# A change to a kernel

A Trainium2 kernel in raw Bass. Each change is traced through the code before it is run; then its result is given, and at the end why.

## The inputs

From the reference program:

~~~python
kernel_name = 'mk_cond_resid_d2_seqx_r2_319e91'
~~~

The reference program's inputs, by name, type and shape:

~~~text
x: float32 [8, 512, 2048]
itok_B_6_15: int32 [8]
itok_B_0_23: int32 [8]
L0_cond_base_weight: float32 [2048, 2048]
L0_cond_base_bias: float32 [2048]
L0_cond_lora_A_w: float32 [32, 16, 2048]
L0_cond_lora_B_w: float32 [32, 2048, 16]
L1_cond_W: float32 [2048, 2048]
L1_cond_b: float32 [2048]
L1_cond_lora_As: float32 [32, 2048, 16]
L1_cond_lora_Bs: float32 [32, 16, 2048]
~~~

## The kernel

This version passes the check below. Parts that the changes do not touch are left out, as marked.

~~~python
import concourse.bass as bass
from concourse import mybir
from contextlib import ExitStack
P = 128
PRODUCTS = (
    ("M5", ((0, 0), (0, 1)), +1, ((1, 1),), 0, (((0, 0), -1), ((0, 1), +1))),
    ("M3", ((0, 0),), 0, ((0, 1), (1, 1)), -1, (((0, 1), +1), ((1, 1), +1))),
    ("M2", ((1, 0), (1, 1)), +1, ((0, 0),), 0, (((1, 0), +1), ((1, 1), -1))),
    ("M4", ((1, 1),), 0, ((1, 0), (0, 0)), -1, (((0, 0), +1), ((1, 0), +1))),
    ("M1", ((0, 0), (1, 1)), +1, ((0, 0), (1, 1)), +1, (((0, 0), +1), ((1, 1), +1))),
    ("M7", ((0, 1), (1, 1)), -1, ((1, 0), (1, 1)), +1, (((0, 0), +1),)),
    ("M6", ((1, 0), (0, 0)), -1, ((0, 0), (0, 1)), +1, (((1, 1), +1),)),
)
NPROD = len(PRODUCTS)
M5, M3, M2, M4, M1, M7, M6 = range(NPROD)
UP = {M3: (1, 0, +1), M4: (0, 1, +1), M7: (0, 2, -1), M6: (1, 2, +1)}
UP_AFTER = {M3: (5, 6, 7, 8, 12, 13, 14, 15), M7: (4, 5, 6, 7, 12, 13, 14, 15)}
B_SPLIT_AT = {M3: (2, 3, 6, 7, 10, 11, 13, 14), M7: (1, 2, 5, 6, 9, 10, 13, 14)}
B_LOAD_AT = {M3: (-4, -3, -2, -1, 3, 4, 7, 8), M7: (-4, -3, -2, -1, 2, 3, 6, 7)}
for late, early in ((M4, M3), (M6, M7)):
    for table in (UP_AFTER, B_SPLIT_AT, B_LOAD_AT):
        table[late] = table[early]
DOWN = {M5: (1, 0), M3: (1, 1), M2: (0, 0), M4: (0, 1)}
DOWN_ORDER = (M5, M3, M2, M4)
# ... lines 25 to 27 left out
def two_layer_lora_kernel(nc, x_t, ids0, ids1, w0_t, w1_t, bias0, bias1,
# ... lines 29 to 34 left out
    MT = w0_t.shape[0]
    DIM = KT * P
    SLOTS, RANK, _ = lora_b0.shape
    MH = MT // 2
# ... lines 39 to 44 left out
    STEPS = MH * 2
# ... lines 46 to 50 left out
    BANKS = 4
    B_PLACES = 4
    assert KT == MT and MH == 8 and KH == 8 and BATCH * RANK == P and R2 == 32 and TT == 4
# ... lines 54 to 56 left out
    NG = NQ * STEPS
    GROUPS = KT // 4
    PAIRS = [(2 * mp + mm, h) for mp in range(MH // 2) for h in range(2) for mm in range(2)]
    FOURS = [(4 * mq + mm, h) for mq in range(MH // 4) for h in range(2) for mm in range(4)]
# ... lines 61 to 67 left out
    UPD_BASE = [MH * sum(N_UPD[:i]) for i in range(NPROD)]
    UPD_PASS = MH * sum(N_UPD)
# ... lines 70 to 80 left out
    def evict_at(q, m):
        ups = q % NPROD in (M4, M3) and q // NPROD >= PRE
        return 1 + (UP_AFTER[q % NPROD][m] if ups else finished(q, m))
    def evictions(g):
        q, j = divmod(g, STEPS)
        out = []
        for late in (1, 0):
            if 0 <= q - late < NQ:
                out += [(q - late, m) for m in range(MH) if evict_at(q - late, m) == j + late * STEPS]
        return out
    UPS = [i for i in range(NPROD) if i in UP]
    def b_unit(q, m):
        pl, i = divmod(q, NPROD)
        return ((pl - PRE) * len(UPS) + UPS.index(i)) * MH + m
    def b_units_at(g, table):
        out = []
        for q in (g // STEPS, g // STEPS + 1):
            if PRE * NPROD <= q < NQ and q % NPROD in UP:
                out += [(q, m) for m in range(MH) if q * STEPS + table[q % NPROD][m] == g]
# ... lines 100 to 105 left out
    def x_tiles_at(g, at, first=None):
        out = []
        for k in range(KH):
            for q in (g // STEPS - 1, g // STEPS):
                if 0 <= q < NQ - 1 and q * STEPS + (first if first and q == 0 else at)[k] == g:
# ... lines 111 to 117 left out
    def is_sum_w(g):
        return len(PRODUCTS[(g // STEPS) % NPROD][1]) == 2
# ... lines 120 to 134 left out
    PARTS_AT = {g: [n for n, p in enumerate(PARTS) if p[2] == g] for g in range(-1, STEPS)}
# ... lines 136 to 138 left out
    def parts_split(g):
        return [n for n in range(2, NPART) if PART_G_AT[n] == g + 1]
# ... lines 141 to 150 left out
    with ctx:
# ... lines 152 to 336 left out
        def stores(b, pl):
            return sum(MH // 2 if by_columns(p, b) else MH for p in range(pl))
# ... lines 339 to 354 left out
        U_DIAG_AT = {(0, M5, 10): (0, 1), (0, M3, 1): (0, 0), (0, M6, 3): (1, 1), (1, M2, 2): (1, 0)}
        def bank_of(q, m):
            return acc[m % 2 if q == 0 else (q * MH + m) % BANKS]
        def wa_count(s):
            return (s // RAW - STEPS // RAW + 1) * 16
        def second_no(s):
            return SUM_STEPS[s] - STEPS
        def wb_count(s):
            return (second_no(s) // RAW2 + 1) * 16
        def slot_free_step(n):
            q, k = divmod(n, KH)
            return q * STEPS + freed(q, k // KS) + 1
# ... lines 367 to 380 left out
        A_SPLIT_IN = {M5: 1, M3: 2, M2: 3, M6: 4}
        def is_late(pl, i):
            return pl < PRE and i == M2 or pl == 0 and i == M5
        def a_unit_at(g):
            q, j = divmod(g, STEPS)
            pl, i = divmod(q, NPROD)
            if i in A_SPLIT_IN and j == (A_SPLIT_LATE if is_late(pl, i) else A_SPLIT_AT) and pl * 4 + A_SPLIT_IN[i] < NPL * 4:
                return pl * 4 + A_SPLIT_IN[i]
            return None
        P_LOAD_AT = {M3: (2, 3, 4, 10), M4: (2, 8, 15, 22)}
        P_ADD_AT = {M3: (4, 7, 10, 14), M4: (5, 11, 18, 25)}
        P_STORE_AT = {i: tuple(at + 1 for at in ats) for i, ats in P_ADD_AT.items()}
        def quarters_at(g, table):
            out = []
            for q in (g // STEPS - 1, g // STEPS):
                pl, i = divmod(q, NPROD)
                if 0 <= pl < PRE and i in table:
                    out += [(pl * 2 + 1 - DOWN[i][0], e) for e, at in enumerate(table[i]) if q * STEPS + at == g]
# ... lines 399 to 409 left out
        C_ADD = [((1, 1), M5, tuple(range(8, 16))), ((0, 1), M3, tuple(range(0, 16, 2))),
                 ((0, 0), M2, tuple(range(1, 16, 2))), ((1, 0), M6, tuple(range(1, 9)))], [
                 ((0, 1), M3, tuple(range(0, 16, 2))), ((1, 1), M2, tuple(range(1, 16, 2))),
                 ((0, 0), M4, tuple(range(0, 8))), ((1, 0), M6, tuple(range(1, 9)))]
        C_TURN_AT = ((M7, 2), (M6, 11))
        def scale_at(g):
            q, j = divmod(g, STEPS)
# ... lines 417 to 426 left out
        def _(sp):
# ... lines 428 to 441 left out
            def load_w(s):
                q, j = divmod(s, STEPS)
# ... lines 444 to 447 left out
                if q == M3:
                    n = PART_OF[m // 2, h]
                    sp.wait_ge(part_stored[n % PRAW], (n // PRAW + 1) * 16)
                if s == M2 * STEPS:
                    for i_v in range(PRAW):
                        sp.wait_ge(part_stored[i_v], NPART // PRAW * 16)
                if pl == PRE and j == 0 and i in (M5, M2):
# ... lines 455 to 459 left out
                sp.dma_start(w_raw[:, r, :], w_t[oh * MH + m, :, col:col + SW]).then_inc(wa_loaded[r], 16)
# ... lines 461 to 537 left out
            def store(q, m):
                pl, i = divmod(q, NPROD)
                for u, (blk, _) in enumerate(PRODUCTS[i][5]):
                    if FINAL[blk] == (i, u):
# ... lines 542 to 544 left out
                        if pl < PRE:
# ... lines 546 to 549 left out
                            o, row = (2 * pl + th) * TT, (oh * MH + m) * P
# ... lines 551 to 555 left out
                            sp.dma_start(wc_t[o:o + TT, :, row:(oh * MH + m + 1) * P].rearrange("o p n -> p o n"), src
                                         ).then_inc(out_stored[b], 16)
                        else:
                            sp.dma_start(out_t[2 * (pl - PRE) + th, oh * MH + m, :, :], c_out[:, b, m, :]
# ... lines 560 to 583 left out
            for g in range(NG):
                q, j = divmod(g, STEPS)
# ... lines 586 to 591 left out
                if STEPS <= s < NG:
# ... lines 593 to 624 left out
                if q == M3 and j < 2:
# ... lines 626 to 628 left out
                if q == M3 and j == AG_STORE_AT:
# ... lines 630 to 632 left out
                if q == M3 and j in X_BY_A1_LO + X_BY_A1_TWICE:
# ... lines 634 to 637 left out
                if pl + 1 < NPL and i in (M7, M6) and j == 2:
                    sp.wait_ge(x_summed, n_sums(q) + KH)
                    if pl < PRE:
                        sp.wait_ge(c_scaled, (pl * 4 + (2 if i == M7 else 3)) * KH)
                if pl + 1 < NPL and i == M7 and j >= 2 and (j % 2 == 0 or j == 15):
                    load_x(pl + 1, 1, 1, (j - 1) // 2)
                if pl + 1 < NPL and i == M6:
                    for n in range(2 * KH):
                        if j == 2 + n * 14 // 16:
                            load_x(pl + 1, 0, 1 - n // KH, n % KH)
                if pl > 0 and i == M3 and j == 0:
                    sp.wait_ge(c_scaled, min(pl, PRE) * 2 * KT)
                if pl > 0 and i == M3 and j % 2 == 0:
                    load_x(pl, 1, 0, j // 2)
                for b in b_units_at(g, B_LOAD_AT):
                    load_b(*b)
                for lead in (32, 4):
                    v = a_unit_at(g + lead)
                    if v is not None and lead == (32 if v % 4 == 0 else 4):
                        if v < PRE * 4:
                            load_a_pre(v)
                        elif v % 2 == 0:
                            load_a(v // 2)
                for e in quarters_at(g, P_STORE_AT):
                    store_p(*e)
                for e in quarters_at(g, P_LOAD_AT):
                    load_q(*e)
                if g >= 2:
                    for qq, m in evictions(g - 2):
                        store(qq, m)
            for g in range(NG, NG + 4):
                for qq, m in evictions(g - 2):
                    store(qq, m)
            for qq, m in evictions(NG + 2):
                store(qq, m)
            for b in range(4):
                sp.wait_ge(out_stored[b], stores(b, NPL) * 16)
        @block.gpsimd
        def _(pool):
            nc.gpsimd.memset(ident[:, :], 1.0).then_inc(ident_made, 1)
            pool.wait_ge(ident_made, 1)
            nc.gpsimd.affine_select(ident[:, :], ident[:, :], [[-1, P]], ALU.is_equal, 0.0,
                                    base=0, channel_multiplier=1).then_inc(ident_made, 1)
            nc.gpsimd.iota(lane[:, :], [[0, 2]], base=0, channel_multiplier=1).then_inc(lane_made, 1)
            nc.gpsimd.memset(ids_spread[:, :], float(RANK)).then_inc(ids_spread_made, 1)
            pool.wait_ge(ids_spread_made, 1)
            nc.gpsimd.affine_select(ids_spread[:, :], ids_spread[:, :], [[1, P]], ALU.is_ge, 0.0,
                                    base=0, channel_multiplier=-RANK).then_inc(ids_spread_made, 1)
            pool.wait_ge(ids_spread_made, 2)
            nc.gpsimd.affine_select(ids_spread[:, :], ids_spread[:, :], [[-1, P]], ALU.is_ge, 0.0,
                                    base=RANK - 1, channel_multiplier=RANK).then_inc(ids_spread_made, 1)
            nc.gpsimd.memset(mask[:, :], 2.0).then_inc(mask_made, 1)
            pool.wait_ge(mask_made, 1)
            nc.gpsimd.affine_select(mask[:, :], mask[:, :], [[-RANK, BATCH], [0, RANK]], ALU.is_ge, 0.0,
                                    base=0, channel_multiplier=1).then_inc(mask_made, 1)
            pool.wait_ge(mask_made, 2)
            nc.gpsimd.affine_select(mask[:, :], mask[:, :], [[RANK, BATCH], [0, RANK]], ALU.is_ge, 0.0,
                                    base=RANK - 1, channel_multiplier=-1).then_inc(mask_made, 1)
            def gather_rows(layer, rows, table, landed):
                pool.wait_ge(gather_made, 1)
                nc.gpsimd.indirect_dma_start(rows[:, :], None, table.rearrange("s r n -> (s r) n"),
                                             bass.IndirectOffsetOnAxis(ap=gather[:, layer:layer + 1], axis=0)
                                             ).then_inc(landed, 16)
            pool.wait_ge(a1_loaded, BATCH * 16)
            gather_rows(0, b0_rows, lora_b0, b0_loaded)
            for s in range(2, STEPS):
                (n0, n1), mm = sum_parts(s), s % 2
                pool.wait_ge(part_copied, 2 * n1 + mm + 1)
                if s >= RAW:
# ... lines 707 to 713 stand in the diff
                for n in range(GROUPS) if th == 0 else ():
                    pool.wait_ge(gp_done, NPART)
                    part = slice(4 * n, 4 * n + 4)
                    nc.gpsimd.tensor_tensor(a1_twice[:, part, :, :], f(a1_hi[:, part, :, :]), f(a1_lo[:, part, :, :]),
                                            ALU.add).then_inc(a1_summed, 1)
                    pool.wait_ge(a1_summed, 2 * n + 1)
                    nc.gpsimd.tensor_tensor(a1_twice[:, part, :, :], a1_twice[:, part, :, :], a1_twice[:, part, :, :],
                                            ALU.add).then_inc(a1_summed, 1)
                for m in range(KH):
                    pool.wait_ge(c_updated, upd_count(M5, m, th))
                    pool.wait_ge(x_loaded[th], KH * 16)
                    pool.wait_ge(u_diag_added, u_diag_count(0, th))
                    nc.gpsimd.tensor_tensor(c_of(0, th, m), c_of(0, th, m), x_of(0, th, m),
                                            ALU.add).then_inc(resid_added, 1)
            for s in range(STEPS, NG):
                sign = PRODUCTS[s // STEPS % NPROD][2]
                if is_sum_w(s):
                    r, n = s % RAW, second_no(s)
                    pool.wait_ge(wa_loaded[r], wa_count(s))
                    pool.wait_ge(wb_loaded[n % RAW2], wb_count(s))
                    nc.gpsimd.tensor_tensor(w_raw[:, r, :], w_raw[:, r, :], w_second[:, n % RAW2, :],
                                            ALU.add if sign > 0 else ALU.subtract).then_inc(w_summed, 1)
        @block.scalar
        def _(act_e):
            def copy_part(n, mm):
                act_e.wait_ge(part_filled, 2 * n + mm + 1)
                if n >= PRAW and mm == 0:
                    pair, mg, _ = PARTS[n - PRAW]
                    act_e.wait_ge(part_stored[n % PRAW], n // PRAW * 16)
                    act_e.wait_ge(vp_lo_ready, n - PRAW + 1)
                    if pair < 4:
                        act_e.wait_ge(w_summed, 4 * pair + 2 * (mg % 2) + 2)
                nc.scalar.activation(v_part[:, n % PRAW, mm, :], part_bank[mm][:, :], ACT.Copy).then_inc(part_copied, 1)
            def split_part_hi(n):
                act_e.wait_ge(part_copied, 2 * n + 2)
                if n >= 2:
                    act_e.wait_ge(gp_done, n - 1)
                nc.scalar.activation(flat(vp_hi[:, n % 2, :, :]), flat(v_part[:, n % PRAW, :, :]),
                                     ACT.Copy).then_inc(vp_hi_ready, 1)
            def copy_part_g(n):
                pair = PART_ENDS[n]
                act_e.wait_ge(gp_done, n + 1)
                nc.scalar.activation(g_row[pair // 2][:, pair % 2 * 2 * P:(pair % 2 + 1) * 2 * P], part_g[:, 0:2 * P],
                                     ACT.Copy, scale=2.0).then_inc(gp_copied, 1)
            def w_split_hi(s):
                r = s % RAW
                if is_sum_w(s):
                    act_e.wait_ge(w_summed, SUM_STEPS[s + 1])
                else:
                    act_e.wait_ge(wa_loaded[r], wa_count(s))
                if s >= RING:
                    act_e.wait_ge(step_done, s - RING + 1)
                nc.scalar.activation(flat(w_hi[:, s % RING, :, :]), w_raw[:, r, :], ACT.Copy).then_inc(w_hi_ready, 1)
            def x_split_hi(q, k):
                n = q * KH + k
                if n >= XRING:
                    act_e.wait_ge(step_done, slot_free_step(n - XRING))
                if len(PRODUCTS[q % NPROD][3]) == 2:
                    ns = n_sums(q) + k
                    act_e.wait_ge(x_summed, ns + 1)
                    src = shaped(q // NPROD, x_sum[x_bank(ns)][:, :])
                else:
                    if q == 0:
                        act_e.wait_ge(x_first[k // 2], 16)
                    else:
                        wait_x(act_e, q, 0)
                    src = x_tile(q, 0, k)
                nc.scalar.activation(shaped(q // NPROD, xop_hi[:, n % XRING, :]), src, ACT.Copy).then_inc(x_hi_ready, 1)
            def a_split_hi(v):
                act_e.wait_ge(down_done, v)
                if v < PRE * 4:
                    if v % 2 == 0:
                        act_e.wait_ge(a_pre_summed, v // 2 + 1)
                    else:
                        act_e.wait_ge(a_pre_loaded, a_pre_count(v))
                    nc.scalar.activation(a_split[:, :, :, :].rearrange("p k c n -> p (k c n)"), b_half0[:, :],
                                         ACT.Copy).then_inc(a_hi_ready, 1)
                    return
                w = v - PRE * 4
                act_e.wait_ge(a_loaded, (w // 2 + 1) * 32)
                if w % 2 == 0:
                    act_e.wait_ge(a_summed, w // 2 + 1)
                for which in range(2):
                    nc.scalar.activation(a_split[:, :, :, which * RANK:(which + 1) * RANK], a_copies(v, which),
                                         ACT.Copy).then_inc(a_hi_ready, 1)
# ... lines 799 to 805 left out
            def h_split_hi(pl, th):
                u = h_unit(pl, th)
                act_e.wait_ge(down_done, u * 2 + 2)
                if pl > PRE:
                    act_e.wait_ge(up_done, b_unit((pl - 1) * NPROD + (M7 if th == 0 else M6), MH - 1) + 1)
                else:
                    act_e.wait_ge(h_bias_loaded, 48)
                    act_e.wait_ge(c_turned, PRE * 2)
                b = 2 * (pl - PRE) + th
                nc.scalar.activation(h_split[:, th, :], h_acc[:, :], ACT.Identity,
                                     bias=h_bias[:, b:b + 1]).then_inc(h_hi_ready, 1)
            def load_second(s):
                if not (STEPS <= s < NG and is_sum_w(s)):
                    return
                q, j = divmod(s, STEPS)
                pl, i = divmod(q, NPROD)
                m, h = order(q)[j]
                oh, dh = PRODUCTS[i][1][1]
                n = second_no(s)
                if s == M2 * STEPS:
                    for i_v in range(PRAW):
                        act_e.wait_ge(part_stored[i_v], NPART // PRAW * 16)
                if pl == PRE and j == 0 and i in (M5, M2):
                    for b in range(4):
                        act_e.wait_ge(out_stored[b], stores(b, PRE if i == M2 else 1) * 16)
                if n >= RAW2:
                    act_e.wait_ge(w_summed, STEPS + n - RAW2 + 1)
                else:
                    act_e.wait_ge(g_turned, GROUPS)
                col = (dh * KH + h * KS) * P
                act_e.dma_start(w_second[:, n % RAW2, :], w_source(pl)[oh * MH + m, :, col:col + SW]
                                ).then_inc(wb_loaded[n % RAW2], 16)
            for l, ids_d in enumerate((ids0, ids1)):
                act_e.dma_start(ids[0:1, l, :], ids_d.rearrange("(o n) -> o n", o=1)).then_inc(ids_loaded, 16)
            for l, ids_d in enumerate((ids0, ids1)):
                act_e.dma_start(ids_col[:, l:l + 1], ids_d.rearrange("(b o) -> b o", o=1)).then_inc(ids_col_loaded, 16)
            act_e.wait_ge(ident_made, 2)
            nc.scalar.activation(h_bias[:, :], ident[:, 0:BATCH], ACT.Copy, scale=0.0).then_inc(h_bias_zero, 1)
            act_e.wait_ge(ids_loaded, 32)
            for b in range(BATCH // 2):
                slot = act_e.value_load(ids[0:1, 1, b:b + 1], min_val=0, max_val=SLOTS - 1)
                act_e.dma_start(a1_raw[:, b, :, :], lora_a1[bass.ds(slot, 1), :, :]
                                .rearrange("o p (k r) -> (o p) k r", r=RANK)).then_inc(a1_loaded, 16)
            def split_a1_hi(mg):
                part = slice(mg * KS, (mg + 1) * KS)
                act_e.wait_ge(a1_loaded, BATCH * 16)
                nc.scalar.activation(a1_hi[:, part, :, :], a1_raw[:, :, part, :].rearrange("p b k r -> p k b r"),
                                     ACT.Copy).then_inc(a1_hi_ready, 1)
            w_split_hi(0)
            for k in range(KS):
                x_split_hi(0, k)
            w_split_hi(1)
            for n in PARTS_AT[-1]:
                split_part_hi(n)
            n0, n1 = PARTS_AT[0]
            for mm in range(2):
                copy_part(n0, mm)
                split_a1_hi(A1_ORDER[mm])
            for mm in range(2):
                copy_part(n1, mm)
            for mg in A1_ORDER[2:]:
                split_a1_hi(mg)
            for n in PARTS_AT[0]:
                split_part_hi(n)
            for n in PARTS_AT[1]:
                for mm in range(2):
                    copy_part(n, mm)
            for g in range(NG):
                q, j = divmod(g, STEPS)
                pl, i = divmod(q, NPROD)
                if g + 2 < NG:
                    w_split_hi(g + 2)
# ... lines 878 to 883 stand in the diff
                for n in PART_ENDS:
                    if PART_G_AT[n] == g:
                        copy_part_g(n)
                for n in parts_split(g)[1:] if g > 1 else []:
                    split_part_hi(n)
                for n in PARTS_AT.get(g, []) if g > 1 else []:
                    for mm in range(2):
                        copy_part(n, mm)
                if g == 2:
                    act_e.wait_ge(t_copied, 4)
                    act_e.wait_ge(bias_loaded, 32)
                    nc.scalar.activation(b0t_hi[:, :, 0:P], b0t_raw[:, :, :], ACT.Copy).then_inc(b0t_hi_ready, 1)
                    nc.scalar.activation(b0t_hi[:, :, P:], bias[:, 0, :].rearrange("p (k o) -> p k o", o=1)
                                         .broadcast_to([P, KT, 2]), ACT.Copy).then_inc(b0t_hi_ready, 1)
                if g == 3:
                    act_e.wait_ge(a_pre_summed, 1)
                    a_split_hi(0)
                    act_e.wait_ge(b1_loaded, 16)
                    act_e.wait_ge(b0t_stored, 16)
                    act_e.wait_ge(b0t_lo_ready, 2)
                    nc.scalar.activation(b1_hi[:, :], b1_rows[:, :], ACT.Copy).then_inc(b1_hi_ready, 1)
                if g == 4:
                    act_e.wait_ge(e_masked, 1)
                    nc.scalar.activation(e_hi[:, :], e_bd[:, :], ACT.Copy).then_inc(e_hi_ready, 1)
                for b in b_units_at(g, B_SPLIT_AT):
                    b_split_hi(*b)
                for qq, k in x_tiles_at(g, X_HI_AT, X_SPLIT_FIRST):
# ... lines 911 to 918 stand in the diff
                dve.wait_ge(t_filled, n + 1)
                nc.vector.tensor_copy(dst, t_bank[n % TBANKS][:, :]).then_inc(t_copied, 1)
            def split_part_lo(n):
                dve.wait_ge(vp_hi_ready, n + 1)
                nc.vector.tensor_tensor(flat(vp_lo[:, n % 2, :, :]), flat(v_part[:, n % PRAW, :, :]),
                                        f(flat(vp_hi[:, n % 2, :, :])), ALU.subtract).then_inc(vp_lo_ready, 1)
            def w_split_lo(s):
                dve.wait_ge(w_hi_ready, s + 1)
                nc.vector.tensor_tensor(flat(w_lo[:, s % RING, :, :]), w_raw[:, s % RAW, :],
                                        f(flat(w_hi[:, s % RING, :, :])), ALU.subtract).then_inc(w_lo_ready, 1)
            def x_add(q, k):
                if len(PRODUCTS[q % NPROD][3]) == 2:
                    sign = PRODUCTS[q % NPROD][4]
                    for which in range(2):
                        wait_x(dve, q, which)
                    ns = n_sums(q) + k
                    if ns < 2:
                        dve.wait_ge(t_copied, T_USES)
                    elif KH <= ns < KH + XS:
                        dve.wait_ge(ag_added, GROUPS)
                    else:
                        dve.wait_ge(x_lo_ready, SUM_TILES[x_bank_before(ns)] + 1)
                    nc.vector.tensor_tensor(shaped(q // NPROD, x_sum[x_bank(ns)][:, :]), x_tile(q, 0, k), x_tile(q, 1, k),
                                            ALU.add if sign > 0 else ALU.subtract).then_inc(x_summed, 1)
            def x_split_lo(q, k):
                n = q * KH + k
                dve.wait_ge(x_hi_ready, n + 1)
                if len(PRODUCTS[q % NPROD][3]) == 2:
                    src = shaped(q // NPROD, x_sum[x_bank(n_sums(q) + k)][:, :])
                else:
                    src = x_tile(q, 0, k)
                lo, hi = (shaped(q // NPROD, xop[:, n % XRING, :]) for xop in (xop_lo, xop_hi))
                nc.vector.tensor_tensor(lo, src, f(hi),
                                        ALU.subtract).then_inc(x_lo_ready, 1)
            def a_add(v):
                if v < PRE * 4:
                    if v % 2 == 0:
                        dve.wait_ge(a_pre_loaded, a_pre_count(v))
                        nc.vector.tensor_tensor(b_half0[:, :], b_half0[:, :], b_half1[:, :], ALU.add
                                                ).then_inc(a_pre_summed, 1)
                    return
                w = v - PRE * 4
                if w % 2 == 0:
                    other = (1 - a_half(v)) * KH
                    dve.wait_ge(a_loaded, (w // 2 + 1) * 32)
                    nc.vector.tensor_tensor(a_raw[:, :, other:other + KH, :], a_raw[:, :, 0:KH, :], a_raw[:, :, KH:KT, :],
                                            ALU.add).then_inc(a_summed, 1)
            def a_split_lo(v):
                dve.wait_ge(a_hi_ready, a_hi_count(v))
                if v < PRE * 4:
                    nc.vector.tensor_tensor(flat(a_lo[:, :, :]), b_half0[:, :], f(a_split[:, :, :, :].rearrange("p k c n -> p (k c n)")),
                                            ALU.subtract).then_inc(a_lo_ready, 1)
                    return
                half = a_half(v) if v % 2 else 1 - a_half(v)
                nc.vector.tensor_tensor(a_split[:, :, 1, :].rearrange("p k (t r) -> p t k r", t=2),
                                        a_raw[:, :, half * KH:(half + 1) * KH, :],
                                        f(a_split[:, :, 0, :]).rearrange("p k (t r) -> p t k r", t=2),
                                        ALU.subtract).then_inc(a_lo_ready, 1)
            def b_split_lo(q, m):
                bu = b_unit(q, m)
                rows = slice(3 * R2, P)
                dve.wait_ge(b_hi_ready, bu + 1)
                nc.vector.scalar_tensor_tensor(b_split[rows, bu % 2, :], b_home(bu)[rows, :],
                                               float(UP[q % NPROD][2]), f(b_split[rows, bu % 2, :]),
                                               ALU.mult, ALU.subtract).then_inc(b_lo_ready, 1)
            def h_split_lo(pl, th):
                u = h_unit(pl, th) - PRE * 2
                b = 2 * (pl - PRE) + th
                rows = slice(2 * R2, 3 * R2)
                dve.wait_ge(h_hi_ready, u + 1)
# ... lines 989 to 1043 left out
            def evict(q, m):
# ... lines 1045 to 1047 left out
                else:
                    dve.wait_ge(step_done, q * STEPS + finished(q, m) + 1)
                bank = shaped(pl, bank_of(q, m)[:, :])
                if q == M5 and m == 0:
                    dve.wait_ge(t_filled, E_USE + 1)
                if q == M5 and m == 2:
                    dve.wait_ge(t_filled, T_USES)
                if q == M5 and m == 4:
                    dve.wait_ge(small_stored, 3 * 16)
                if q == M3 and m == 0:
# ... lines 1058 to 1060 left out
                for u, (blk, sign) in enumerate(PRODUCTS[i][5]):
# ... lines 1062 to 1065 left out
                    if turn == 0 and pl > 0:
                        dve.wait_ge(out_stored[b], stores(b, pl) * 16)
                    if q == M5:
                        nc.vector.tensor_scalar(c, bank, float(sign), None, ALU.mult).then_inc(c_updated, 1)
                        continue
                    if turn == 0:
                        old = x_of(pl, b, m)
                        wait_block(dve, pl, b)
                        if oh == pl:
                            dve.wait_ge(u_diag_added, u_diag_count(pl, th))
                    else:
                        old = c
                        i_old, u_old, _ = TOUCHES[blk][turn - 1]
                        dve.wait_ge(c_updated, upd_count(pl * NPROD + i_old, m, u_old))
                        if (q, blk) == (M3, (0, 1)):
                            dve.wait_ge(resid_added, m + 1)
                        if (q, blk) == (M4, (0, 0)):
                            dve.wait_ge(resid_added, KH + m + 1)
                    if pl >= PRE and BIAS_AT[blk] == (i, u):
                        col = oh * MH + m
                        nc.vector.scalar_tensor_tensor(c, bank, c_bias[:, col:col + 1], old,
                                                       ALU.add, ALU.add).then_inc(c_updated, 1)
                    elif sign > 0:
                        nc.vector.tensor_tensor(c, bank, old, ALU.add).then_inc(c_updated, 1)
                    else:
                        nc.vector.tensor_tensor(c, old, bank, ALU.subtract).then_inc(c_updated, 1)
                    if pl < PRE and FINAL[blk] == (i, u) and oh == pl and m // TT == th:
                        tile = c_pre[:, b, m % TT, m, :] if by_columns(pl, b) else c_out[:, b, m, m % TT * P:(m % TT + 1) * P]
                        dve.wait_ge(c_updated, upd_count(q, m, u))
                        nc.vector.tensor_tensor(tile, tile, ident[:, :], ALU.subtract).then_inc(c_diag_done, 1)
            dve.wait_ge(lane_made, 1)
            nc.vector.tensor_single_scalar(lane[:, :], lane[:, :], RANK - 1, ALU.bitwise_and).then_inc(lane_made, 1)
            def copy_first(n, mm):
                dve.wait_ge(part_filled, 2 * n + mm + 1)
                nc.vector.tensor_copy(v_part[:, n, mm, :], part_bank[mm][:, :]).then_inc(part_copied, 1)
            def sum_first(mm):
                dve.wait_ge(part_filled, 2 + mm + 1)
                dve.wait_ge(part_copied, mm + 1)
                nc.vector.tensor_tensor(w_raw[:, mm, :], part_bank[mm][:, :], v_part[:, 0, mm, :], ALU.add
                                        ).then_inc(w_summed, 1)
            def split_a1_lo(mg):
                part = slice(mg * KS, (mg + 1) * KS)
                dve.wait_ge(a1_hi_ready, A1_ORDER.index(mg) + 1)
                nc.vector.tensor_tensor(a1_lo[:, part, :, :], a1_raw[:, :, part, :].rearrange("p b k r -> p k b r"),
                                        f(a1_hi[:, part, :, :]), ALU.subtract).then_inc(a1_lo_ready, 1)
            copy_first(0, 0)
            copy_first(0, 1)
            dve.wait_ge(ids_col_loaded, 32)
            nc.vector.tensor_copy(ids_value[:, :], ids_col[:, :]).then_inc(ids_value_made, 1)
            sum_first(0)
            copy_first(1, 0)
            sum_first(1)
            for k in range(KS):
                x_split_lo(0, k)
            w_split_lo(0)
            copy_first(1, 1)
            dve.wait_ge(lane_made, 2)
            dve.wait_ge(rows_found, 1)
            nc.vector.scalar_tensor_tensor(gather[:, :], acc[1][:, 0:2], 1.0, lane[:, :], ALU.mult, ALU.add
                                           ).then_inc(gather_made, 1)
            w_split_lo(1)
            for n in PARTS_AT[-1]:
                split_part_lo(n)
            for mg in A1_ORDER:
                split_a1_lo(mg)
            for n in PARTS_AT[0]:
                split_part_lo(n)
            for n in range(4):
                t_copy(n, flat(b0t_raw[:, 4 * n:4 * n + 4, :]))
# ... lines 1135 to 1142 stand in the diff
                if g == 0:
# ... lines 1144 to 1154 stand in the diff
                    nc.vector.tensor_tensor(b_half0[:, :], flat(b0t_raw[:, 0:KH, :]), flat(b0t_raw[:, KH:KT, :]),
                                            ALU.add).then_inc(a_pre_summed, 1)
                    dve.wait_ge(b0t_hi_ready, 2)
                    dve.wait_ge(bias_loaded, 32)
                    nc.vector.tensor_tensor(b0t_lo[:, :, P:], bias[:, 0, :].rearrange("p (k o) -> p k o", o=1)
                                            .broadcast_to([P, KT, 2]), f(b0t_hi[:, :, P:]),
                                            ALU.subtract).then_inc(b0t_lo_ready, 1)
                    nc.vector.tensor_tensor(b0t_lo[:, :, 0:P], b0t_raw[:, :, :], f(b0t_hi[:, :, 0:P]),
                                            ALU.subtract).then_inc(b0t_lo_ready, 1)
                if g == 4:
                    a_split_lo(0)
                    dve.wait_ge(t_filled, E_USE + 1)
                    dve.wait_ge(mask_made, 3)
                    bank = t_bank[E_USE % TBANKS]
                    hi = P + 2
                    nc.vector.tensor_copy(e_bd[:, :], bank[:, 0:P]).then_inc(e_added, 1)
                    nc.vector.tensor_scalar(e_col[:, :], bank[:, P:P + 1], 2.0, None, ALU.mult).then_inc(e_added, 1)
                    dve.wait_ge(e_added, 2)
                    nc.vector.tensor_tensor(e_bd[:, :], bank[:, hi:hi + P], e_bd[:, :], ALU.add).then_inc(e_added, 1)
                    nc.vector.scalar_tensor_tensor(e_col[:, :], bank[:, hi + P:hi + P + 1], 2.0, e_col[:, :],
                                                   ALU.mult, ALU.add).then_inc(t_copied, 1)
                    dve.wait_ge(e_added, 3)
                    nc.vector.tensor_tensor(e_bd[:, :], e_bd[:, :], mask[:, :], ALU.mult).then_inc(e_masked, 1)
                    dve.wait_ge(b1_hi_ready, 1)
                    nc.vector.tensor_tensor(b1_lo[:, :], b1_rows[:, :], f(b1_hi[:, :]),
                                            ALU.subtract).then_inc(b1_lo_ready, 1)
                if g == 5:
                    dve.wait_ge(e_hi_ready, 1)
                    nc.vector.tensor_tensor(e_lo[:, :], e_bd[:, :], f(e_hi[:, :]), ALU.subtract
                                            ).then_inc(e_lo_ready, 1)
                    nc.vector.tensor_tensor(b1d_rows[:, :], b1_rows[:, DIM // 2:], b1_rows[:, 0:DIM // 2],
                                            ALU.subtract).then_inc(b1d_ready, 1)
                if g - 1 in Q_AFTER:
                    for n in range(2):
                        e = 2 * Q_AFTER.index(g - 1) + n
                        t_copy(Q_USE + e, q_rows[:, e * T:(e + 1) * T])
                if g == 8:
                    dve.wait_ge(t_copied, T_USES)
                    nc.vector.tensor_tensor(qd_rows[:, :], q_rows[:, DIM // 2:], q_rows[:, 0:DIM // 2],
                                            ALU.subtract).then_inc(qd_ready, 1)
                if q == M3 and j in AG_AT:
                    n = AG_AT.index(j)
                    dve.wait_ge(g_turned, n + 1)
                    dve.wait_ge(a1_summed, 2 * n + 2)
                    if n == 0:
                        for i_v in range(PRAW):
                            dve.wait_ge(part_stored[i_v], NPART // PRAW * 16)
                    nc.vector.tensor_tensor(
                        ag[:, :, 4 * n:4 * n + 4, :], a1_twice[:, 4 * n:4 * n + 4, :, :].rearrange("p i b r -> p b i r"),
                        x_sum[n % XS][:, :].rearrange("p (i b r) -> p b i r", i=4, b=BATCH),
                        ALU.add).then_inc(ag_added, 1)
                if j == 4 and i in (M4, M3) and PRE <= pl < NPL:
                    h_split_lo(pl, DOWN[i][0])
                if (pl, i, j) in U_DIAG_AT:
                    dve.wait_ge(ident_made, 2)
                    add_u_diagonal(*U_DIAG_AT[pl, i, j])
                for b in b_units_at(g, B_SPLIT_AT):
                    b_split_lo(*b)
                for qq, k in x_tiles_at(g, X_LO_AT, X_SPLIT_FIRST):
                    if k >= 2:
                        x_split_lo(qq, k)
                for qq, k in x_tiles_at(g, X_SUM_AT, X_SUM_FIRST):
                    x_add(qq, k)
                for qq, k in x_tiles_at(g, X_LO_AT, X_SPLIT_FIRST):
                    if k < 2:
                        x_split_lo(qq, k)
                if (n := scale_at(g)) is not None:
                    scale_c(n)
                for e in quarters_at(g, P_ADD_AT):
                    p_add(*e)
                if pl < PRE and (i, j) in C_TURN_AT:
                    c_reduce(pl * 2 + C_TURN_AT.index((i, j)))
# ... lines 1227 to 1233 stand in the diff
            def turn(n, tiles):
                bank = t_bank[n % TBANKS]
                if n >= TBANKS:
                    pe.wait_ge(t_copied, n - TBANKS + 1)
                for i, tile in enumerate(tiles):
                    last = nc.tensor.transpose(bank[:, i * P:(i + 1) * P], tile, ident[:, :])
                last.then_inc(t_filled, 1)
            def cat(a1, kt):
                return a1[:, kt, :, :].rearrange("p b r -> p (b r)")
            def make_e():
                bank = t_bank[E_USE % TBANKS]
                pe.wait_ge(t_copied, E_USE - TBANKS + 1)
                pe.wait_ge(a1_lo_ready, len(A1_ORDER))
                pe.wait_ge(b0t_lo_ready, 2)
                n = P + 2
                for kt in range(KT):
                    nc.tensor.matmul(bank[:, 0:2 * n].rearrange("p (d n) -> p d n", d=2), cat(a1_hi, kt),
                                     b0t_pair[:, :, kt * n:(kt + 1) * n], start=(kt == 0), stop=False)
                    mm = nc.tensor.matmul(bank[:, n:2 * n], cat(a1_lo, kt), b0t_hi[:, kt, :],
                                          start=False, stop=(kt == KT - 1))
                mm.then_inc(t_filled, 1)
            def make_q(i):
                n = Q_USE + i
                bank = t_bank[n % TBANKS]
                part = slice(i * T, (i + 1) * T)
                pe.wait_ge(t_copied, n - TBANKS + 1)
                pe.wait_ge(e_lo_ready, 1)
                pe.wait_ge(b1_lo_ready, 1)
                nc.tensor.matmul(bank[:, :], e_hi[:, :], b1_hi[:, part], start=True, stop=False)
                nc.tensor.matmul(bank[:, :], e_lo[:, :], b1_hi[:, part], start=False, stop=False)
                nc.tensor.matmul(bank[:, :], e_hi[:, :], b1_lo[:, part], start=False, stop=True).then_inc(t_filled, 1)
            def turn_part(n, mm):
                bank = part_bank[mm]
                if mm == 0:
                    pe.wait_ge(part_loaded[n % PIN], (n // PIN + 1) * 16)
                if n > 0:
                    pe.wait_ge(part_copied, 2 * (n - 1) + mm + 1)
                for ml in range(KS):
                    last = nc.tensor.transpose(bank[:, ml * P:(ml + 1) * P],
                                               w0_part[:, n % PIN, ml, mm * P:(mm + 1) * P], ident[:, :])
                last.then_inc(part_filled, 1)
            def add_part_g(n):
                pair, mg, _ = PARTS[n]
                pe.wait_ge(vp_lo_ready, n + 1)
                if n < 2 + 2:
                    pe.wait_ge(a1_lo_ready, A1_ORDER.index(mg) + 1)
                if ended(n) > 0:
                    pe.wait_ge(gp_copied, ended(n))
                first = n == min(m for m, p in enumerate(PARTS) if p[0] == pair)
                for ml in range(KS):
                    mt = mg * KS + ml
                    vh, vl = (v[:, n % 2, :, ml * P:(ml + 1) * P] for v in (vp_hi, vp_lo))
                    out = part_g[:, 0:2 * P].rearrange("p (d n) -> p d n", d=2)
                    nc.tensor.matmul(out, cat(a1_hi, mt), vh, start=(first and ml == 0), stop=False)
                    nc.tensor.matmul(out, cat(a1_lo, mt), vh, start=False, stop=False)
                    mm = nc.tensor.matmul(out, cat(a1_hi, mt), vl, start=False, stop=(n in PART_ENDS and ml == KS - 1))
                mm.then_inc(gp_done, 1)
            def turn_g(n):
                bank = x_sum[n % XS]
                if n == 0:
                    pe.wait_ge(x_lo_ready, 2 * KH)
                    pe.wait_ge(gp_copied, len(PART_ENDS) - 1)
                if n == 2:
                    pe.wait_ge(part_copied, 2 * NPART)
                if n == 3:
                    pe.wait_ge(gp_copied, len(PART_ENDS))
                if n >= XS:
                    pe.wait_ge(ag_added, n - XS + 1)
                for i in range(4):
                    last = nc.tensor.transpose(bank[:, i * P:(i + 1) * P], g_row[n][:, i * P:(i + 1) * P], ident[:, :])
                last.then_inc(g_turned, 1)
            def down(q, ks):
# ... lines 1306 to 1309 left out
                for k in ks:
                    n = q * KH + k
                    if k == 0:
                        pe.wait_ge(a_lo_ready, v + 1)
                        if which == 0:
                            if u == 0:
                                pass
                            elif u <= PRE * 2:
# ... lines 1318 to 1361 left out
            for q in range(NQ):
                pl, i = divmod(q, NPROD)
                for j, (m, h) in enumerate(order(q)):
                    s = q * STEPS + j
# ... lines 1366 to 1370 left out
                    elif s == 1:
# ... lines 1372 to 1378 left out
                    if h == 0:
                        if q == 0 and m < 2:
                            pass
                        elif q == 0:
                            pe.wait_ge(c_updated, evicted(0, m - 2))
                        elif q == 1 and m < 2:
                            pe.wait_ge(c_updated, evicted(0, MH - 2 + m))
                        elif q == 1 and m == 2:
                            pe.wait_ge(part_copied, 2 * NPART)
                        elif q == 1 and m == 3:
                            pe.wait_ge(gp_copied, len(PART_ENDS))
                        else:
                            qq, mm_ = divmod(q * MH + m - BANKS, MH)
                            pe.wait_ge(c_updated, evicted(qq, mm_))
# ... lines 1393 to 1431 left out
                    if q == M3 and j in TURN_G_AT:
# ... lines 1433 to 1438 left out
                    if pl >= PRE and i in UP:
                        for m_up in range(MH):
# ... lines 1441 to 1479 left out
~~~

## The check

Each version is built for the chip and then run in the instruction-level simulator with its race detector on. The run must end, and the outputs must be finite and agree with the reference within bounds. A version can fail by a data race, a semaphore race, a deadlock, NaN or inf, wrong values, a read of memory that it has not written, or a refusal by the build. The simulator fills memory that was never written with NaN and refuses most reads of bytes that still belong to an earlier tile. The race detector takes semaphore waits and drains, with what follows from them, as order. Queue order serves between TensorE's matmuls and transposes, except in the row-tile case below; on another engine it does not order a compute instruction's write after an earlier compute instruction's read, whatever the distance. It also counts as data races, when nothing orders them, two engines on one PSUM bank and 32-partition quadrant, reads included; two matmuls from different row tiles of one tiling mode into one bank and quadrant; and two Pool instructions in which different Q7 cores both read or both write the same 16 partitions, the cores being counted from each operand's start partition. A wait on an engine's compute instruction covers its earlier compute instructions. Most reads of SBUF or PSUM bytes last written under another tensor's name are refused, padding included.

## Change 1, to the kernel above

~~~diff
--- before.py
+++ after.py
@@ -707,7 +707,7 @@
                     pool.wait_ge(w_lo_ready, s - RAW + 1)
                 nc.gpsimd.tensor_tensor(w_raw[:, s % RAW, :], v_part[:, n0 % PRAW, mm, :],
                                         v_part[:, n1 % PRAW, mm, :], ALU.add).then_inc(w_summed, 1)
-                if s == 3:
+                if s == 5:
                     pool.wait_ge(a1_lo_ready, len(A1_ORDER))
                     gather_rows(1, b1_rows, lora_b1, b1_loaded)
             for th in (1, 0):
@@ -878,6 +878,8 @@
                 if g == 0:
                     for k in range(KS, KH):
                         x_split_hi(0, k)
+                elif (v := a_unit_at(g - 1)) is not None:
+                    a_split_hi(v)
                 load_second(g + 2 + RAW2)
                 for n in parts_split(g)[:1] if g > 1 else []:
                     split_part_hi(n)
@@ -911,8 +913,6 @@
                     x_split_hi(qq, k)
                 if j == 4 and i in (M4, M3) and pl >= PRE:
                     h_split_hi(pl, DOWN[i][0])
-                if (v := a_unit_at(g)) is not None:
-                    a_split_hi(v)
         @block.vector
         def _(dve):
             def t_copy(n, dst):
@@ -1135,8 +1135,10 @@
             for g in range(NG + 4):
                 q, j = divmod(g, STEPS)
                 pl, i = divmod(q, NPROD)
+                for n in parts_split(g) if g == STEPS - 1 else []:
+                    split_part_lo(n)
                 for qq, m in evictions(g):
-                    if qq == M5 and m >= MH - 2:
+                    if qq == M5 and m == MH - 1:
                         evict(qq, m)
                 if g + 2 < NG:
                     w_split_lo(g + 2)
@@ -1144,11 +1146,11 @@
                     for k in range(KS, KH):
                         x_split_lo(0, k)
                 for qq, m in evictions(g):
-                    if qq == M5 and 2 <= m < MH - 2 or qq == M3:
+                    if qq == M5 and 2 <= m < MH - 1 or qq == M3:
                         evict(qq, m)
                 if (v := a_unit_at(g)) is not None:
                     a_add(v)
-                for n in parts_split(g) if g > 1 else []:
+                for n in parts_split(g) if g > 1 and g != STEPS - 1 else []:
                     split_part_lo(n)
                 if g == 2:
                     dve.wait_ge(t_copied, 4)
@@ -1227,7 +1229,7 @@
                 for qq, m in evictions(g):
                     if qq == M5 and m < 2 or qq > M3:
                         evict(qq, m)
-                if (v := a_unit_at(g)) is not None:
+                if g > 0 and (v := a_unit_at(g - 1)) is not None:
                     a_split_lo(v)
         @block.tensor
         def _(pe):
~~~

### Trace

1. Hunks in order.
 - Pool: the layer-1 gather (`b1_rows`, `b1_loaded`) moves from after sum `s == 3` to after sum `s == 5`, with its wait on `a1_lo_ready`.
 - Activation queue: `a_split_hi(v)` leaves the end of iteration g and goes into iteration g+1 after `w_split_hi`, as an `elif` of `g == 0` (`a_split`, `b_half0`, `a_raw`, `a_hi_ready`).
 - Vector, top of loop: at g = 15 `split_part_lo` moves to the front (`vp_lo`, `vp_lo_ready`). Only m = 7 of M5 is evicted before `w_split_lo`; m = 6 goes after it (`c_updated`).
 - Vector, end of loop: `a_split_lo(v)` moves from the end of g to the end of g+1 (`a_lo_ready`).

2. Gather: can Activation wait on `b1_loaded` before Pool can reach the DMA? Activation at g = 3 first runs `w_split_hi(5)`, and then reaches `act_e.wait_ge(b1_loaded, 16)`. If the step-5 operand is a sum, that split waits for `w_summed` at `SUM_STEPS[6]`. Steps 0 and 1 are summed by `sum_first` on Vector, and steps 2 to 15 by Pool, so the count there is 6 and sum 5 is complete. Pool then needs only `a1_lo_ready` and `gather_made`. Vector raises both before its g loop, through `split_a1_lo` and the `gather` instruction. No cycle passes through g = 3.

3. Gather, memory: a later write could clash with a reader. The printed readers are `b1_hi` (after `b1_loaded`), then `b1_lo` and `b1d_rows`, both behind `dve.wait_ge(b1_hi_ready, 1)` at g = 4. If `b1_rows` shares bytes with the a1 staging, `pool.wait_ge(a1_lo_ready, len(A1_ORDER))` moved with the DMA. The allocation is left out. Operands and DMA form are unchanged.

4. Activation: what does `a_split_hi(v)` now cross? Between the end of g and its new place there is only `w_split_hi(g + 3)`. That one waits for an operand and for `step_done` of g+3-RING+1. Since `a_split_hi` precedes `load_second` and the part splits in g+1, and followed everything in g, nothing else is swapped. `RING` is left out, so which step must be done cannot be numbered.

5. Are all units still issued once? The `elif` runs for g ≥ 1 and asks `a_unit_at(g - 1)`. The only miss would be a unit at g = NG-1. There pl = NPL-1 and i = M6 give pl*4+4 = NPL*4, which fails `< NPL * 4`. On Vector, g runs to NG+3 and the guard `g > 0` keeps out -1. For g past NG the same bound gives None. Unit 0 stays explicit at Activation g = 3 and Vector g = 4.

6. Sources and slots of the A split. Even units need `a_add(v)`, which stays at Vector iteration g, before `a_split_hi` in g+1; the waits are `a_pre_summed` and `a_summed`. Overwriting `a_split` needs `act_e.wait_ge(down_done, v)`, still the first line. `a_split_lo` waits `a_hi_ready` at `a_hi_count(v)`. TensorE reads after `pe.wait_ge(a_lo_ready, v + 1)`. Does a later read meet the next load into `b_half0` or `a_raw`? Those loads' waits (`load_a_pre`, `load_a`) are left out; their issue is tied to the next unit, 4 or 32 steps ahead of it, so no printed line shows a missing order.

7. Does Vector hold `a_split_lo(v)` behind something that needs the down product of v? In the new place it follows all of g+1. Ordinary evictions there wait for `finished + 1`, that is step g. `w_split_lo(g + 3)` needs the Activation split of step 4, ahead of `a_split_hi`. `x_split_lo` in g+1 needs `x_split_hi`, which stands after `a_split_hi` on Activation; that instruction waits only for the previous down, the load and the add, so no loop arises.
 Unit v is consumed in the following product: M5 splits unit 1 for M3, M3 splits 2 for M2, M2 splits 3 for M4, M6 splits 4 for the next M5. Even a split in step 15 would land in Vector iteration 0 of the consumer, whose evictions ask for step 15 of the old product. A down product in the consumer comes after that in TensorE order. `A_SPLIT_AT`, `A_SPLIT_LATE` and the down placement are left out.

8. `h_split_lo` at j = 4 of M3 or M4 now may come before an `a_split_lo` from j = 3. It needs `down_done` of u*2+2, the current product's unit, whose A operand was split a product earlier. The unit split in M3 is for M2. No circle.

9. Vector at g = 15. Products in M5 use two banks (`acc[m % 2 ...]`), consistent with `PAIRS`: m = 6 finishes at step 14, m = 7 at step 15. So `evictions(15)` is m = 6 and `evictions(16)` is m = 7. The new tests `m == MH - 1` and `2 <= m < MH - 1` still cover each m once, and m = 6 still precedes m = 7, so `c_updated` counts keep their meaning.

10. Could the early `split_part_lo` block that eviction for ever? `parts_split(15)` are the parts added at step 16. Vector waits `vp_hi_ready` n+1; Activation waits `gp_done` n-1, two parts back, due by step 15. TensorE at steps 12 and 13 needs evictions of m = 4 and 5 (iterations 11 and 12), and steps 14 and 15 are h = 1 with no bank wait. Only step 16 waits `evicted(0, 6)`. `w_lo` of steps 15 and 16 was issued at g = 13 and 14.

11. Activation at g = 15 reaches the part splits after `w_split_hi(17)`. Its reload of a `w_raw` slot can depend on `w_lo` of 17-RAW at most, an earlier iteration. `load_second(17 + RAW2)` acts only if a sum step is reached, and M3 has a single W block, so it would need s ≥ 32. Any `copy_part_g` at 15 rests on parts whose lo split was made at g = 14. The wait is finite.

12. `vp_lo[n % 2]` reuse: order runs add of part n-2, `gp_done`, `split_part_hi(n)`, `vp_hi_ready`, `split_part_lo(n)`. The move keeps that chain. The later loop excludes g = 15, so no double increment. Bank 0 is read for m = 6 after its `step_done` wait, and TensorE rewrites bank 0 at step 16 only after `evicted(0, 6)`.

13. Weighing. No printed line gives a race, a lost unit or a changed value. The riskiest access is TensorE's read of the A split for the down product, now fed one Vector iteration later; `pe.wait_ge(a_lo_ready, v + 1)` closes it as a hazard. What remains is a deadlock if the hidden down placement or a small `RING` puts that wait ahead of a `step_done` that Activation or Vector needs first. The forecast is a pass, with deadlock as the main alternative.

Verdict before the run: it passes the check (chance of passing: 75 in 100).

### Result

The version passed the check. It also gave the right result on a Trainium2 chip.

## Why change 1 passed

A near version deadlocked:

~~~text
DeadlockException: Deadlock detected!
simulate(): machine quiescent with 18 timeline(s) still parked — deadlock:
  core 0 I-15962: parked on SemWait { wait: SyncWait { sync_type: semaphore, id: 139, ant_name: Some("vp_lo_ready"), wait_mode: sem_ge_imm, wait_value: Some(31), wait_reg: None }, receive_overhead_ns: 12 }
  core 0 I-2904: parked on SemWait { wait: SyncWait { sync_type: semaphore, id: 140, ant_name: Some("gp_done"), wait_mode: sem_ge_imm, wait_value: Some(32), wait_reg: None }, receive_overhead_ns: 35 }
[cut]
~~~

From that version to this one:

~~~diff
--- before.py
+++ after.py
@@ -1151,5 +1151,5 @@
                 if (v := a_unit_at(g)) is not None:
                     a_add(v)
-                for n in parts_split(g) if 1 < g < STEPS - 1 else []:
+                for n in parts_split(g) if g > 1 and g != STEPS - 1 else []:
                     split_part_lo(n)
                 if g == 2:
~~~

The place most likely to break is the late part splits. Vector now calls `split_part_lo` from two loops. The front loop runs only at `g == STEPS - 1`. The later loop must therefore cover every other g above 1, on both sides of 15.

The line `for n in parts_split(g) if g > 1 and g != STEPS - 1 else []:` does that. It skips only g = 15, so each remaining part raises `vp_lo_ready` once.

The near version had `if 1 < g < STEPS - 1`, which also dropped every g from 16 on. A part whose add comes at step 17 or later was then never split low. The message shows a wait on `vp_lo_ready` for 31. This is likely `pe.wait_ge(vp_lo_ready, n + 1)` in `add_part_g(30)`. If so, the count stopped at 30, so part 30 was the first one lost. The second timeline waits for `gp_done` at 32, which is raised only by `add_part_g`; it is likely `copy_part_g(31)` or Pool's wait for `NPART`.

Moving the g = 15 splits ahead of the m = 6 eviction closes no circle: `split_part_hi(n)` asks for the copies of its own part (`part_copied` 2n+2) and for `gp_done` n-1, and TensorE first needs `evicted(0, 6)` at step 16.

The deciding rule comes from the code: each awaited increment must still be issued. The message confirms it.

The trace in hindsight. The forecast was right. Steps 9 to 12 decided it: eviction order, the wait for `evicted(0, 6)` at step 16, and the part-split chain. 

Step 12 is incomplete. "The later loop excludes g = 15, so no double increment" tests duplication, but not that splits at g of 16 and above remain, which is what the near version lost.

Steps 3, 4, 6 and 7 rested on left-out allocation, `RING`, load waits and down placement. The pass settles the doubt in step 13: the later A split with this `RING` makes no deadlock.

To carry over. When some trips of a loop are moved to another place by a guard, list the trips on both sides of the moved one and check that the two guards together issue each increment exactly once.
